# A change to a kernel

A Trainium2 kernel in Tile for eight cores. Each change is traced through the code before it is run; then its result is given, and at the end why.

## The inputs

From the reference program:

~~~python
kernel_name = 'mk_recurrent_d1_jaxref_r8_b58ba0'
_drawn_inputs = setup_float32
def setup_float32(seed: int=0):
    np.random.seed(seed)
    _w = jnp.asarray
    def _L0_attn_setup():
        import jax, jax.numpy as jnp
        import numpy as np
        EMBED_DIM = 256
        NUM_HEADS = 32
        HEAD_DIM = EMBED_DIM // NUM_HEADS
        BATCH = 2
        SEQ_LEN = 256
        key = jax.random.key(0)
        ks = jax.random.split(key, 5)
        scale = 1.0 / np.sqrt(EMBED_DIM)
        x = jax.random.normal(ks[0], (BATCH, SEQ_LEN, EMBED_DIM), dtype=jnp.float32)
        Wq = jax.random.normal(ks[1], (EMBED_DIM, EMBED_DIM), dtype=jnp.float32) * scale
        Wk = jax.random.normal(ks[2], (EMBED_DIM, EMBED_DIM), dtype=jnp.float32) * scale
        Wv = jax.random.normal(ks[3], (EMBED_DIM, EMBED_DIM), dtype=jnp.float32) * scale
        Wo = jax.random.normal(ks[4], (EMBED_DIM, EMBED_DIM), dtype=jnp.float32) * scale
        return {'x': x, 'Wq': Wq, 'Wk': Wk, 'Wv': Wv, 'Wo': Wo}
    _L0_attn_in = _L0_attn_setup()
    def _L0_ffn_setup():
        import jax, jax.numpy as jnp
        import numpy as np
        N_GROUP = 8
        TOPK_GROUP = 3
        TOP_K = 6
        ROUTED_SCALE = 1.0
        key = jax.random.key(0)
        ks = jax.random.split(key, 8)
        B, S, H, I, E = (2, 256, 256, 128, 32)
        SI = 2 * I
        s = 0.02
        return {'hidden_states': jax.random.normal(ks[0], (B, S, H), jnp.float32), 'gate_weight': jax.random.normal(ks[1], (E, H), jnp.float32) * s, 'w1': jax.random.normal(ks[2], (E, I, H), jnp.float32) * s, 'w2': jax.random.normal(ks[3], (E, H, I), jnp.float32) * s, 'w3': jax.random.normal(ks[4], (E, I, H), jnp.float32) * s, 'sw1': jax.random.normal(ks[5], (SI, H), jnp.float32) * s, 'sw2': jax.random.normal(ks[6], (H, SI), jnp.float32) * s, 'sw3': jax.random.normal(ks[7], (SI, H), jnp.float32) * s}
    _L0_ffn_in = _L0_ffn_setup()
    _d = {'L0_attn_x': _L0_attn_in['x'], 'L0_attn_Wq': _L0_attn_in['Wq'], 'L0_attn_Wk': _L0_attn_in['Wk'], 'L0_attn_Wv': _L0_attn_in['Wv'], 'L0_attn_Wo': _L0_attn_in['Wo'], 'L0_ffn_gate_weight': _L0_ffn_in['gate_weight'], 'L0_ffn_w1': _L0_ffn_in['w1'], 'L0_ffn_w2': _L0_ffn_in['w2'], 'L0_ffn_w3': _L0_ffn_in['w3'], 'L0_ffn_sw1': _L0_ffn_in['sw1'], 'L0_ffn_sw2': _L0_ffn_in['sw2'], 'L0_ffn_sw3': _L0_ffn_in['sw3']}
    _x0 = _d['L0_attn_x']
    _d['L0_attn_x'] = jax.random.normal(jax.random.fold_in(jax.random.key(0), 1), (8, 512, 256), dtype=_x0.dtype)
    del _x0
    return _d
def setup_float32(seed=0):
    import zlib
    import numpy as np
    out = dict(_drawn_inputs(seed))
    spreads = {}
    factors = {'L0_attn_Wq': 7.196,
     'L0_attn_Wk': 7.267,
     'L0_attn_Wv': 7.167,
     'L0_attn_Wo': 7.189,
     'L0_ffn_gate_weight': 8.0,
     'L0_ffn_w1': 8.0,
     'L0_ffn_w2': 8.0,
     'L0_ffn_w3': 8.0,
     'L0_ffn_sw1': 7.606,
     'L0_ffn_sw2': 7.551,
     'L0_ffn_sw3': 7.53}
    for name, (base, spread) in spreads.items():
        noise = np.random.default_rng([zlib.crc32(name.encode()), seed]).standard_normal(out[name].shape)
        drawn = base * np.exp(spread * noise) if base else spread * noise
        out[name] = jnp.asarray(drawn.astype(out[name].dtype))
    for name, factor in factors.items():
        out[name] = (out[name] * factor).astype(out[name].dtype)
    return out
def setup_inputs():
    return {k: jnp.asarray(v).astype(jnp.bfloat16) for k, v in setup_float32(0).items()}
~~~

## The kernel

This version passes the check below.

~~~python
import numpy as np
import concourse.bass as bass
import concourse.tile as tile
from concourse import mybir
from concourse.masks import make_identity
BF = mybir.dt.bfloat16
F32 = mybir.dt.float32
F32R = mybir.dt.float32r
ALU = mybir.AluOpType
ACT = mybir.ActivationFunctionType
X = mybir.AxisListType.X
GROUPS = [list(range(8))]
ALL = ("core_a", "core_b", "hbm")
def input_shard_spec():
    return {
        "L0_attn_x": (ALL, None, None),
        "L0_ffn_w1": (ALL, None, None),
        "L0_ffn_w2": (ALL, None, None),
        "L0_ffn_w3": (ALL, None, None),
        "L0_ffn_sw1": (ALL, None),
        "L0_ffn_sw2": (ALL, None),
        "L0_ffn_sw3": (ALL, None),
        "L0_attn_Wv": (ALL, None),
    }
ENG = mybir.EngineType
NTANH = 3
def kernel(tc: tile.TileContext, ins: dict, outs: list) -> None:
    nc = tc.nc
    with tc.manual_schedule(engines={ENG.PE, ENG.Activation, ENG.DVE, ENG.Pool, ENG.SP}):
        _body(tc, nc, ins, outs[0])
def _body(tc, nc, ins, out):
    from contextlib import ExitStack
    x_d = ins["L0_attn_x"]
    act = nc.scalar.activation
    ISC = float(1.0 / np.sqrt(8.0))
    V, P_, T = nc.vector, nc.gpsimd, nc.tensor
    with ExitStack() as st:
        sb = st.enter_context(tc.sbuf_pool(name="sb", bufs=1))
        wk = st.enter_context(tc.sbuf_pool(name="wk", bufs=3))
        dr = st.enter_context(tc.tile_pool(name="dr", bufs=1, space=bass.MemoryType.DRAM))
        ps_m = st.enter_context(tc.psum_pool(name="ps_m", bufs=2))
        ps_h = st.enter_context(tc.psum_pool(name="ps_h", bufs=2))
        ps_y = st.enter_context(tc.psum_pool(name="ps_y", bufs=2))
        def S(name, shape, dt=BF):
            return sb.tile(shape, dt, name=name)
        gw = S("gw", [32, 256])
        xb = S("xb", [128, 4, 256])
        w1n = S("w1n", [128, 4, 256])
        w3n = S("w3n", [128, 4, 256])
        w2n = S("w2n", [128, 4, 2, 128])
        wq, wkk, wo = [S(n, [128, 2, 256]) for n in ("wq", "wkk", "wo")]
        sw1, sw3, sw2, wv = [S(n, [32, 256]) for n in ("sw1", "sw3", "sw2", "wv")]
        ones = S("ones", [128, 128])
        ident = S("ident", [128, 128])
        identr = S("identr", [128, 128], F32R)
        zer = S("zer", [128, 256])
        scr = S("scr", [128, 1], F32)
        epst = S("epst", [128, 1], F32)
        wsend = S("wsend", [128, 4, 768])
        wa0 = S("wa0", [128, 8, 512])
        wb0 = S("wb0", [128, 8, 256])
        wall = [None] + [S(f"wall{c}", [128, 8, 768]) for c in range(1, 4)]
        ssend = S("ssend", [128, 8, 32])
        sall = S("sall", [128, 8, 8, 32])
        shT = S("shT", [128, 8, 256])
        cebc = S("cebc", [128, 32, 512])
        s_sb = S("s_sb", [128, 4, 256])
        pieces = [(0, 2), (2, 1), (3, 1)]
        osb = [S(f"osb{i}", [128, n, 256]) for i, (j0, n) in enumerate(pieces)]
        oall = [S(f"oall{i}", [128, 8, n, 256]) for i, (j0, n) in enumerate(pieces)]
        ld = nc.sync.dma_start
        nc.scalar.dma_start(out=gw[:], in_=ins["L0_ffn_gate_weight"][:, :])
        ld(out=xb[:], in_=x_d[0, :, :].rearrange("(p j) e -> p j e", j=4))
        w1v = ins["L0_ffn_w1"].rearrange("e i h -> i e h")
        w3v = ins["L0_ffn_w3"].rearrange("e i h -> i e h")
        w2v = ins["L0_ffn_w2"].rearrange("e (k p) i -> p e k i", p=128)
        def ldw(ld, a, b):
            ld(out=w1n[:, a:b], in_=w1v[:, a:b])
            ld(out=w3n[:, a:b], in_=w3v[:, a:b])
            for e in range(a, b):
                ld(out=w2n[:, e], in_=w2v[:, e])
        def ldk(t, key):
            ld(out=t[:], in_=ins[key].rearrange("(k p) f -> p k f", p=128))
        ldw(ld, 0, 1)
        ldk(wkk, "L0_attn_Wk")
        ldk(wq, "L0_attn_Wq")
        ldw(ld, 1, 2)
        for t, key in ((sw1, "L0_ffn_sw1"), (sw3, "L0_ffn_sw3"), (sw2, "L0_ffn_sw2"), (wv, "L0_attn_Wv")):
            ld(out=t[:], in_=ins[key][:, :])
        ldw(ld, 2, 4)
        ldk(wo, "L0_attn_Wo")
        cc = st.enter_context(tc.collective(
            replica_groups=GROUPS, shared_outs=[w[:] for w in [wa0, wb0, sall] + wall[1:] + oall], sems=10))
        V.memset(zer[:], 0.0)
        V.memset(scr[:], 1.0)
        V.memset(ones[:], 1.0)
        V.memset(epst[:], 1e-5)
        act(out=scr[:], in_=scr[:], func=ACT.Sqrt)
        make_identity(nc, ident[:])
        P_.tensor_copy(out=identr[:], in_=ident[:])
        wps = ps_m.tile([128, 256], F32, name="wps", tag="m")
        def warm(n, wps):
            for _ in range(n):
                T.matmul(wps[:], zer[:, 0:128], zer[:], start=True, stop=True)
        warm(10, wps)
        rr = [0]
        def hp(shape, dt, name):
            rr[0] += 1
            k = rr[0] % 3
            if k == 0:
                return ps_m.tile(shape, dt, name=name, tag="m")
            return ps_h.tile(shape, dt, name=name, tag=("h1", "h3")[k - 1])
        def cp(eng, o, i):
            if eng is nc.scalar:
                eng.copy(out=o, in_=i)
            else:
                eng.tensor_copy(out=o, in_=i)
        def transposes(blocks, dst, eng, name, alloc=None):
            n = len(blocks)
            w = blocks[0].shape[0]
            p = (alloc or hp)([128, n, w], BF, name)
            for q, b in enumerate(blocks):
                T.transpose(p[:, q, :], b, ident[:w, :w])
            cp(eng, dst, p[:])
        def mp(shape, dt, name):
            return ps_m.tile(shape, dt, name=name, tag="m")
        def yp(shape, dt, name):
            return ps_y.tile(shape, dt, name=name, tag="y")
        gT = S("gT", [128, 2, 32])
        xrT = S("xrT", [128, 2, 512])
        for k in range(2):
            transposes([xb[:, j, k * 128 : (k + 1) * 128] for j in range(4)],
                       xrT[:, k, :].rearrange("p (j t) -> p j t", j=4), nc.scalar, f"xrp{k}")
            if k == 0:
                transposes([gw[:, q * 128 : (q + 1) * 128] for q in range(2)], gT[:], nc.scalar, "gTp")
        st6 = S("st6", [128, 4, 6], F32)
        mv = S("mv", [128, 4, 2], F32)
        for j in range(4):
            V.bn_stats(out=st6[:, j, :], in_=xb[:, j, :])
        for j in range(4):
            V.bn_aggr(out=mv[:, j, :], in_=st6[:, j, :])
        rstd = S("rstd", [128, 4], F32)
        std = S("std", [128, 4], F32)
        act(out=std[:], in_=mv[:, :, 1], func=ACT.Sqrt, bias=epst[:])
        def wblocks(c):
            b = [w1n[:, c, k * 128 : (k + 1) * 128] for k in range(2)]
            b += [w3n[:, c, k * 128 : (k + 1) * 128] for k in range(2)]
            return b + [w2n[:, c, k, :] for k in range(2)]
        def weights(c, eng, alloc=None):
            transposes(wblocks(c), wsend[:, c, :].rearrange("p (q i) -> p q i", q=6), eng, f"wp{c}", alloc)
        winc = [None] * 6
        def wsendout(c):
            dst, src = {0: (wa0, wsend[:, 0, 0:512]), 4: (wb0, wsend[:, 0, 512:768]),
                        5: (sall, ssend[:].rearrange("p q i -> p (q i)"))}.get(c) or (wall[c], wsend[:, c, :])
            d = dst[:].rearrange("p r q i -> p r (q i)") if c == 5 else dst[:]
            winc[c] = cc.remote_dma_broadcast_einops(d, src, remote_sem=cc.sems[c], repeat="R p f -> S p R f")
        def wwait(c):
            dst = {0: wa0, 4: wb0, 5: sall}.get(c) or wall[c]
            cc.wait_inc(cc.sems[c], winc[c], acquire=[dst[:]])
            if c == 5:
                P_.tensor_copy(out=shT[:].rearrange("p q (r i) -> p q r i", r=8),
                               in_=sall[:].rearrange("p r q i -> p q r i"))
        xc = S("xc", [128, 3, 256], F32)
        P_.tensor_tensor(out=xc[:], in0=xb[:, 1:4, :], in1=mv[:, 1:4, 0:1].to_broadcast([128, 3, 256]),
                         op=ALU.subtract)
        b0 = wblocks(0)
        transposes(b0[:4], wsend[:, 0, 0:512].rearrange("p (q i) -> p q i", q=4), nc.vector, "wp0a")
        transposes(b0[4:], wsend[:, 0, 512:768].rearrange("p (q i) -> p q i", q=2), nc.scalar, "wp0b")
        act(out=scr[:], in_=scr[:], func=ACT.Exp)
        wsendout(0)
        wsendout(4)
        lg_ps = hp([128, 5, 32], F32, "lg_ps")
        for k in range(2):
            T.matmul(lg_ps[:, 4, :], ones[:], gT[:, k, :], start=(k == 0), stop=(k == 1))
        for j in range(4):
            for k in range(2):
                T.matmul(lg_ps[:, j, :], xrT[:, k, j * 128 : (j + 1) * 128], gT[:, k, :],
                         start=(k == 0), stop=(k == 1))
        w1_ps = yp([128, 6, 128], BF, "w1_ps")
        for q, b in enumerate(wblocks(1)):
            T.transpose(w1_ps[:, q, :], b, ident[:])
        wps2 = yp([128, 256], F32, "wps2")
        warm(18, wps2)
        V.reciprocal(out=rstd[:], in_=std[:])
        nmr = S("nmr", [128, 4], F32)
        V.scalar_tensor_tensor(out=nmr[:], in0=mv[:, :, 0], scalar=-1.0, in1=rstd[:], op0=ALU.mult, op1=ALU.mult)
        mg = S("mg", [128, 4, 32], F32)
        V.tensor_tensor(out=mg[:], in0=lg_ps[:, 4:5, :].to_broadcast([128, 4, 32]),
                        in1=mv[:, :, 0:1].to_broadcast([128, 4, 32]), op=ALU.mult)
        xnr = S("xnr", [128, 4, 256], F32R)
        xnT = S("xnT", [128, 2, 512])
        P_.tensor_tensor(out=xnr[:, 1:4, :], in0=xc[:], in1=rstd[:, 1:4].unsqueeze(2).to_broadcast([128, 3, 256]),
                         op=ALU.mult)
        wq32 = S("wq32", [128, 2, 256], F32R)
        wk32 = S("wk32", [128, 2, 256], F32R)
        P_.tensor_copy(out=wk32[:], in_=wkk[:])
        P_.tensor_copy(out=wq32[:], in_=wq[:])
        L = S("L", [128, 4, 32], F32)
        V.tensor_tensor(out=L[:], in0=lg_ps[:, 0:4, :], in1=mg[:], op=ALU.subtract)
        gm = S("gm", [128, 4, 8], F32)
        V.tensor_reduce(out=gm[:].rearrange("p j g -> p (j g)"),
                        in_=L[:].rearrange("p j (g q) -> p (j g) q", q=4), axis=X, op=ALU.max)
        g8 = S("g8", [128, 4, 8], F32)
        for j in range(4):
            V.max(out=g8[:, j, :], in_=gm[:, j, :])
        ex = S("ex", [128, 4, 32], F32)
        nb = S("nb", [128, 4], F32)
        V.scalar_tensor_tensor(out=nb[:], in0=g8[:, :, 0], scalar=-1.0, in1=rstd[:], op0=ALU.mult, op1=ALU.mult)
        zz = S("zz", [128, 4], F32)
        def xnr_act(j):
            act(out=xnr[:, j, :], in_=xb[:, j, :], func=ACT.Identity, bias=nmr[:, j : j + 1], scale=rstd[:, j : j + 1])
        xnr_act(0)
        for j in range(4):
            act(out=ex[:, j, :], in_=L[:, j, :], func=ACT.Exp, bias=nb[:, j : j + 1], scale=rstd[:, j : j + 1],
                accum_out=zz[:, j : j + 1])
        ind = S("ind", [128, 4, 8], F32)
        V.tensor_tensor(out=ind[:], in0=gm[:], in1=g8[:, :, 2:3].to_broadcast([128, 4, 8]), op=ALU.is_lt)
        ml = S("ml", [128, 4, 32], F32)
        V.scalar_tensor_tensor(
            out=ml[:].rearrange("p j (g q) -> p (j g) q", q=4),
            in0=ind[:].rearrange("p j g -> p (j g)").unsqueeze(2).to_broadcast([128, 32, 4]),
            scalar=-1e30, in1=L[:].rearrange("p j (g q) -> p (j g) q", q=4), op0=ALU.mult, op1=ALU.add)
        m8 = S("m8", [128, 4, 8], F32)
        for j in range(4):
            V.max(out=m8[:, j, :], in_=ml[:, j, :])
        sel = S("sel", [128, 4, 32], F32)
        V.tensor_tensor(out=sel[:], in0=ml[:], in1=m8[:, :, 5:6].to_broadcast([128, 4, 32]), op=ALU.is_ge)
        for k in range(2):
            xp = hp([128, 4, 128], F32R, f"xnp{k}")
            for j in range(4):
                T.transpose(xp[:, j, :], xnr[:, j, k * 128 : (k + 1) * 128], identr[:])
            cp((nc.vector, nc.scalar)[k], xnT[:, k, :].rearrange("p (j t) -> p j t", j=4), xp[:])
        V.tensor_tensor(out=sel[:], in0=sel[:], in1=ex[:], op=ALU.mult)
        ss = S("ss", [128, 4], F32)
        V.tensor_reduce(out=ss[:], in_=sel[:], axis=X, op=ALU.add)
        den = S("den", [128, 4], F32)
        V.scalar_tensor_tensor(out=den[:], in0=zz[:], scalar=1e-20, in1=ss[:], op0=ALU.mult, op1=ALU.add)
        V.reciprocal(out=den[:], in_=den[:])
        comb = S("comb", [128, 4, 32])
        V.tensor_tensor(out=comb[:].rearrange("p j (c r) -> p j r c", r=8),
                        in0=sel[:].rearrange("p j (r c) -> p j r c", c=4),
                        in1=den[:].unsqueeze(2).unsqueeze(3).to_broadcast([128, 4, 8, 4]), op=ALU.mult)
        cp(nc.vector, wsend[:, 1, :].rearrange("p (q i) -> p q i", q=6), w1_ps[:])
        wsendout(1)
        G = S("G", [128, 2, 256], F32R)
        G_ps = yp([128, 2, 256], F32, "G_ps")
        for eb in range(2):
            for j in range(4):
                T.matmul(G_ps[:, eb, :], xnr[:, j, eb * 128 : (eb + 1) * 128], xnr[:, j, :],
                         start=(j == 0), stop=(j == 3))
        M = S("M", [128, 2, 256], F32R)
        A = S("A", [128, 2, 256])
        smax = S("smax", [128, 2], F32)
        zrow = S("zrow", [128, 2], F32)
        cT = S("cT", [32, 4, 128])
        ce_d = dr.tile([32, 512], BF, name="ce_d")
        def e_ce():
            cT_ps = mp([32, 4, 128], BF, "cT_ps")
            for j in range(4):
                T.transpose(cT_ps[:, j, :], comb[:, j, :], ident[:])
            V.tensor_copy(out=cT[:], in_=cT_ps[:])
            ld(out=ce_d[:], in_=cT[:].rearrange("e j t -> e (j t)"))
            for lo, hi in ((8, 12), (12, 20)):
                ld(out=cebc[:, lo:hi, 0:256], in_=ce_d[lo:hi, 0:256].partition_broadcast(128))
        def e_ce0b():
            nc.gpsimd.dma_start(out=cebc[:, 20:32, 0:256], in_=ce_d[20:32, 0:256].partition_broadcast(128))
        def e_ce1():
            for lo in (0, 16):
                nc.gpsimd.dma_start(out=cebc[:, lo : lo + 16, 256:512],
                                    in_=ce_d[lo : lo + 16, 256:512].partition_broadcast(128))
        att = {}
        def e_M():
            M_ps = yp([128, 2, 256], F32, "M_ps")
            for eb in range(2):
                for k in range(2):
                    T.matmul(M_ps[:, eb, :], G[:, k, eb * 128 : (eb + 1) * 128], wk32[:, k, :],
                             start=(k == 0), stop=(k == 1))
            cp(nc.scalar, M[:], M_ps[:])
        def e_S():
            S_ps = yp([128, 2, 256], F32, "S_ps")
            for eb in range(2):
                for k in range(2):
                    T.matmul(S_ps[:, eb, :], wq32[:, k, eb * 128 : (eb + 1) * 128], M[:, k, :],
                             start=(k == 0), stop=(k == 1))
            V.tensor_reduce(out=smax[:], in_=S_ps[:], axis=X, op=ALU.max)
            V.tensor_scalar(out=smax[:], in0=smax[:], scalar1=-ISC, scalar2=None, op0=ALU.mult)
            att["S"] = S_ps
        def e_exp():
            S_ps = att["S"]
            for eb in range(2):
                act(out=A[:, eb, :], in_=S_ps[:, eb, :], func=ACT.Exp, bias=smax[:, eb : eb + 1], scale=ISC,
                    accum_out=zrow[:, eb : eb + 1])
        def e_shared():
            s_ps = mp([128, 8, 32], BF, "ssp")
            for q in range(8):
                src = (sw1, sw3, sw2, wv)[q // 2]
                T.transpose(s_ps[:, q, :], src[:, (q % 2) * 128 : (q % 2 + 1) * 128], ident[:32, :32])
            cp(nc.scalar, ssend[:], s_ps[:])
            wsendout(5)
        def ce_pe(step):
            n = 2 * step
            cps = mp([128, 2, 256], F32, "cps")
            for q in range(2):
                for j in range(2):
                    T.matmul(cps[:, q, j * 128 : (j + 1) * 128],
                             comb[:, j, n + q : n + q + 1].to_broadcast([128, 128]), ident[:], start=True, stop=True)
            act(out=cebc[:, n : n + 2, 0:256], in_=cps[:], func=ACT.Copy, scale=0.5 if step < NTANH else 1.0)
        SH = -1
        def units(piece, step):
            if step == SH:
                return [([shT[:, k, q * 128 : (q + 1) * 128] for k in range(2)],
                         [shT[:, 2 + k, q * 128 : (q + 1) * 128] for k in range(2)],
                         shT[:, 4 + q, :]) for q in range(2)], None
            per = 2 if pieces[piece][1] == 2 else 4
            n0 = step * per
            r = []
            for n in range(n0, n0 + per):
                w = wall[n // 8][:, n % 8, :] if n >= 8 else wa0[:, n, :]
                r.append(([w[:, k * 128 : (k + 1) * 128] for k in range(2)],
                          [w[:, 256 + k * 128 : 256 + (k + 1) * 128] for k in range(2)],
                          w[:, 512:768] if n >= 8 else wb0[:, n, :]))
            return r, n0
        def front(piece, step):
            j0, nt = pieces[piece]
            t0, nk = j0 * 128, nt * 128
            us, n0 = units(piece, step)
            nu = len(us)
            h1 = ps_h.tile([128, nu, nk], F32, name="h1", tag="h1")
            h3 = ps_h.tile([128, nu, nk], F32, name="h3", tag="h3")
            for q, (a, b, _) in enumerate(us):
                for k in range(2):
                    T.matmul(h1[:, q, :], a[k], xnT[:, k, t0 : t0 + nk], start=(k == 0), stop=(k == 1))
            for q, (a, b, _) in enumerate(us):
                for k in range(2):
                    T.matmul(h3[:, q, :], b[k], xnT[:, k, t0 : t0 + nk], start=(k == 0), stop=(k == 1))
            g = wk.tile([128, nu, nk], BF, name="g", tag="g")
            h = wk.tile([128, nu, nk], BF, name="h", tag="h")
            tanh = piece == 0 and 0 <= step < NTANH
            if tanh:
                th = wk.tile([128, nu, nk], F32, name="th", tag="th")
                act(out=th[:], in_=h1[:], func=ACT.Tanh, scale=0.5)
            else:
                act(out=g[:], in_=h1[:], func=ACT.Silu)
            for f in mid.get((piece, step), []):
                f()
            if n0 is None:
                V.tensor_tensor(out=h[:], in0=h3[:], in1=g[:], op=ALU.mult)
            else:
                u = wk.tile([128, nu, nk], BF, name="u", tag="u")
                V.tensor_tensor(out=u[:], in0=h3[:], in1=cebc[:, n0 : n0 + nu, t0 : t0 + nk], op=ALU.mult)
                if tanh:
                    V.scalar_tensor_tensor(out=g[:], in0=th[:], scalar=1.0, in1=h1[:], op0=ALU.add, op1=ALU.mult)
                V.tensor_tensor(out=h[:], in0=u[:], in1=g[:], op=ALU.mult)
            return h
        ys = [None] * 3
        A0 = list(range(16))
        orders = [A0[:13] + [SH] + A0[13:], [0, 1, 2, SH, 3, 4, 5, 6, 7], [0, 1, 2, 3, 4, 5, 6, 7, SH]]
        oinc = [None] * 3
        def back(piece, step, h):
            us, _ = units(piece, step)
            nt = pieces[piece][1]
            first, lst = step == orders[piece][0], step == orders[piece][-1]
            if first:
                ys[piece] = ps_y.tile([128, nt, 256], F32, name="y", tag="y")
            for q in range(len(us)):
                for jj in range(nt):
                    T.matmul(ys[piece][:, jj, :], h[:, q, jj * 128 : (jj + 1) * 128], us[q][2],
                             start=(first and q == 0 and jj == 0),
                             stop=(lst and q == len(us) - 1), skip_group_check=True)
        parts = [[(0, 128)], [(0, 128)], [(0, 64), (64, 128)]]
        osem = [6, 7, 8]
        def finish(piece):
            j0, nt = pieces[piece]
            gl = wk.tile([128, nt, 256], BF, name="gl", tag="gl")
            act(out=gl[:], in_=ys[piece][:], func=ACT.Silu)
            z = wk.tile([128, nt, 256], BF, name="z", tag="z")
            V.tensor_tensor(out=z[:], in0=gl[:], in1=s_sb[:, j0 : j0 + nt, :], op=ALU.mult)
            V.tensor_tensor(out=osb[piece][:], in0=z[:], in1=xb[:, j0 : j0 + nt, :], op=ALU.add)
            oinc[piece] = []
            for i, (a, b) in enumerate(parts[piece]):
                oinc[piece].append(cc.remote_dma_broadcast_einops(
                    oall[piece][a:b], osb[piece][a:b], remote_sem=cc.sems[osem[piece] + i],
                    repeat="R p a f -> S p R a f"))
        wos = S("wos", [128, 2, 256])
        P = S("P", [128, 2, 256])
        Rt = S("Rt", [128, 2, 256])
        def e_wos():
            V.reciprocal(out=zrow[:], in_=zrow[:])
            for eb in range(2):
                V.tensor_scalar(out=wos[:, eb, :], in0=wo[:, eb, :], scalar1=zrow[:, eb : eb + 1],
                                scalar2=None, op0=ALU.mult)
        def e_P():
            P_ps = mp([128, 2, 256], F32, "P_ps")
            for fb in range(2):
                for k in range(2):
                    T.matmul(P_ps[:, fb, :], A[:, k, fb * 128 : (fb + 1) * 128], wos[:, k, :],
                             start=(k == 0), stop=(k == 1))
            cp(nc.scalar, P[:], P_ps[:])
        def e_R():
            R_ps = mp([128, 2, 256], F32, "R_ps")
            for eb in range(2):
                for k in range(2):
                    T.matmul(R_ps[:, eb, :], shT[:, 6 + k, eb * 128 : (eb + 1) * 128], P[:, k, :], start=(k == 0), stop=(k == 1))
            cp(nc.scalar, Rt[:], R_ps[:])
        def e_s(jp):
            s_ps = mp([128, 2, 256], F32, "s_ps")
            for jj in range(2):
                for k in range(2):
                    j = jp * 2 + jj
                    T.matmul(s_ps[:, jj, :], xnT[:, k, j * 128 : (j + 1) * 128], Rt[:, k, :],
                             start=(k == 0), stop=(k == 1))
            cp(nc.scalar, s_sb[:, jp * 2 : jp * 2 + 2, :], s_ps[:])
        cp(nc.scalar, G[:], G_ps[:])
        wwait(0)
        wwait(4)
        mid = {(0, 0): [lambda: ce_pe(0)]}
        hooks = {
            0: [e_ce, e_M, e_shared, lambda: ce_pe(1)],
            1: [e_S, lambda: ce_pe(2)],
            2: [e_exp, lambda: ce_pe(3), lambda: wwait(1)],
            3: [lambda: weights(2, nc.scalar, mp), lambda: wsendout(2), e_ce0b, e_wos],
            4: [lambda: weights(3, nc.scalar, mp), lambda: wsendout(3)],
            5: [e_ce1, lambda: wwait(2)],
            6: [e_P],
            8: [lambda: wwait(3), lambda: wwait(5)],
            13: [e_R],
            14: [lambda: e_s(0)],
            15: [lambda: e_s(1)],
        }
        pend, done = [], []
        def pop():
            piece, step, h = pend.pop(0)
            back(piece, step, h)
            if step == orders[piece][-1]:
                done.append(piece)
        for piece in range(3):
            for step in orders[piece]:
                h = front(piece, step)
                if done:
                    finish(done.pop())
                pend.append((piece, step, h))
                keep = 2 if (piece, step) == (2, 6) else 1
                while len(pend) > keep:
                    pop()
                if piece == 0:
                    for f in hooks.get(step, []):
                        f()
        while pend:
            pop()
        finish(done.pop())
        ov = out.rearrange("r (p j) e -> p r j e", j=4)
        for i, (j0, nt) in enumerate(pieces):
            for q, (a, b) in enumerate(parts[i]):
                cc.wait_inc(cc.sems[osem[i] + q], oinc[i][q], acquire=[oall[i][a:b]])
                ld(out=ov[a:b, :, j0 : j0 + nt, :], in_=oall[i][a:b])
~~~

## The check

Each version is built for the chip and then run in the instruction-level simulator with its race detector on. The run must end, and the outputs must be finite and agree with the reference within bounds. A version can fail by a data race, a semaphore race, a deadlock, NaN or inf, wrong values, a read of memory that it has not written, or a refusal by the build. The simulator fills memory that was never written with NaN and refuses most reads of bytes that still belong to an earlier tile. Tile gives a tile its slot at its first write; tiles of one tag take their slots in the order in which the code first writes them, while other ready work may be reordered; a deadlock over slots is found when the kernel is built.

## Change 1, to the kernel above

~~~diff
--- before.py
+++ after.py
@@ -291,7 +291,7 @@
                 act(out=A[:, eb, :], in_=S_ps[:, eb, :], func=ACT.Exp, bias=smax[:, eb : eb + 1], scale=ISC,
                     accum_out=zrow[:, eb : eb + 1])
         def e_shared():
-            s_ps = mp([128, 8, 32], BF, "ssp")
+            s_ps = yp([128, 8, 32], BF, "ssp")
             for q in range(8):
                 src = (sw1, sw3, sw2, wv)[q // 2]
                 T.transpose(s_ps[:, q, :], src[:, (q % 2) * 128 : (q % 2 + 1) * 128], ident[:32, :32])
@@ -374,8 +374,9 @@
             gl = wk.tile([128, nt, 256], BF, name="gl", tag="gl")
             act(out=gl[:], in_=ys[piece][:], func=ACT.Silu)
             z = wk.tile([128, nt, 256], BF, name="z", tag="z")
-            V.tensor_tensor(out=z[:], in0=gl[:], in1=s_sb[:, j0 : j0 + nt, :], op=ALU.mult)
-            V.tensor_tensor(out=osb[piece][:], in0=z[:], in1=xb[:, j0 : j0 + nt, :], op=ALU.add)
+            eng = V if piece == 2 else P_
+            eng.tensor_tensor(out=z[:], in0=gl[:], in1=s_sb[:, j0 : j0 + nt, :], op=ALU.mult)
+            eng.tensor_tensor(out=osb[piece][:], in0=z[:], in1=xb[:, j0 : j0 + nt, :], op=ALU.add)
             oinc[piece] = []
             for i, (a, b) in enumerate(parts[piece]):
                 oinc[piece].append(cc.remote_dma_broadcast_einops(
@@ -415,14 +416,14 @@
         wwait(4)
         mid = {(0, 0): [lambda: ce_pe(0)]}
         hooks = {
-            0: [e_ce, e_M, e_shared, lambda: ce_pe(1)],
-            1: [e_S, lambda: ce_pe(2)],
+            0: [e_ce, e_M, lambda: ce_pe(1)],
+            1: [e_S, e_shared, lambda: ce_pe(2)],
             2: [e_exp, lambda: ce_pe(3), lambda: wwait(1)],
             3: [lambda: weights(2, nc.scalar, mp), lambda: wsendout(2), e_ce0b, e_wos],
-            4: [lambda: weights(3, nc.scalar, mp), lambda: wsendout(3)],
-            5: [e_ce1, lambda: wwait(2)],
-            6: [e_P],
-            8: [lambda: wwait(3), lambda: wwait(5)],
+            5: [e_P],
+            6: [lambda: weights(3, nc.scalar, mp), lambda: wsendout(3)],
+            7: [e_ce1, lambda: wwait(2)],
+            8: [lambda: wwait(5), lambda: wwait(3)],
             13: [e_R],
             14: [lambda: e_s(0)],
             15: [lambda: e_s(1)],
@@ -439,7 +440,7 @@
                 if done:
                     finish(done.pop())
                 pend.append((piece, step, h))
-                keep = 2 if (piece, step) == (2, 6) else 1
+                keep = 2 if (piece, step) == (2, 6) or (piece < 2 and step == SH) else 1
                 while len(pend) > keep:
                     pop()
                 if piece == 0:
~~~

### Trace

1. The diff, in order.
 - `e_shared`: the tile `s_ps` ("ssp", [128, 8, 32] BF, 512 bytes per partition) moves from `mp` (pool `ps_m`, tag "m") to `yp` (pool `ps_y`, tag "y", `bufs=2`).
 - `finish`: for pieces 0 and 1 the two `tensor_tensor` calls move from `V` to `P_`; buffers `gl`, `z`, `s_sb`, `osb`, `xb`.
 - Hooks: `e_shared` goes from step 0 to step 1, after `e_S`; `e_P` from 6 to 5; `weights(3)`/`wsendout(3)` from 4 to 6; `e_ce1`/`wwait(2)` from 5 to 7; at 8 `wwait(5)` now precedes `wwait(3)`.
 - `keep`: 2 also at the `SH` step of pieces 0 and 1, touching tag "h" of `wk` (`bufs=3`).

2. Tag "y", in the order of first writes. Before the loop come `w1_ps`, `wps2` and `G_ps`. Hook 0 runs `e_M`, so `M_ps` comes next. `wps2` has no reader, so its slot is free once its warm matmuls are done.

3. Step 0 of piece 0: `front(0,0)`, then `pend` holds one entry and nothing pops. Step 1: `front(0,1)`, `pend` holds two, so `pop` runs `back(0,0)`. There `first` is true and `ys[0]` is first written in tag "y". It takes the slot that `M_ps` did not take. Its last reader is `act(out=gl[:], in_=ys[piece][:]...)` in `finish(0)`, which is called at step (1,1). The slot of `ys[0]` is held from here through all of piece 0.

4. Hook 1 then runs `e_S`. `S_ps` takes the other slot after `cp(nc.scalar, M[:], M_ps[:])`. It is read by the `tensor_reduce` into `smax`, and it is kept: `att["S"] = S_ps`. Its last readers are the two `act(out=A[:, eb, :], in_=S_ps[:, eb, :]...)` in `e_exp`, which is in hook 2.

5. Next in hook 1 is `e_shared`. Question: where does "ssp" get a slot? Both slots are occupied, one by `ys[0]` and the other by `S_ps`. The earliest release is that of `S_ps`, after `e_exp`. The first `T.transpose(s_ps[:, q, :], ...)` must therefore wait for the two Exp activations on ScalarE.

6. Does that wait close a cycle? On ScalarE the code issues `cp(nc.scalar, ssend[:], s_ps[:])` inside `e_shared`, then the `act` of `ce_pe(2)`, then the Tanh of `front(0,2)`, and only then the Exps of `e_exp`. The copy into `ssend` needs the transposes. The transposes need the slot of `S_ps`. That slot needs the Exps, which stand behind the copy in the same queue. The Trainium skill's PSUM page says the ScalarE queue is strict FIFO, so the later Exps cannot overtake the blocked copy once queued in this order.

7. Could the order in the queue differ from the order in the code? `tc.manual_schedule(engines={ENG.PE, ENG.Activation, ENG.DVE, ENG.Pool, ENG.SP})` names Activation and PE, which reads as the written order being kept on them. Its definition is not printed. If ready work could still be lifted, the Exps need only `S_ps` and `smax`, and hoisting them ahead of the copy would break the cycle. That is the one way out.

8. PE has the same difficulty. In written order the transposes of `e_shared` stand before the `cps` matmuls of `ce_pe(2)` and the h1 matmuls of step 2. The Tanh of step 2, ahead of the Exps on ScalarE, needs those h1 matmuls. This is a second path to the same cycle. In the old code "ssp" was in tag "m", where each earlier tile is read by a copy written just after it, so no slot waited on a later hook.

9. `finish` on `P_`: `gl`, `s_sb`, `z`, `xb` and `osb` are all SBUF, and `ys` is still read by `act`. GpSimd therefore touches no PSUM. `s_sb` is written by `e_s(0)` and `e_s(1)` in hooks 14 and 15, before `finish(0)`. Tile orders those accesses, so this is legal.

10. Moved waits. `wall[2]` is first read at n = 16, step 8; `wwait(2)` is in hook 7, which precedes `front(0,8)`. `wall[3]` is first read at n = 24, step 12; `wwait(3)` is in hook 8. `shT` comes from `wwait(5)` in hook 8 and is read at `SH`, after step 12, and in `e_R` at 13. Each wait uses its own `cc.sems[c]`, so swapping 5 and 3 mixes no counts.

11. `e_P` at 5 needs `wos` (hook 3) and `A` (hook 2); both are earlier. `weights(3)` at 6 fills `wsend[:, 3, :]` before its `wsendout(3)`. `e_ce1` at 7 fills columns 256:512 of `cebc`, first read in piece 1. The DMA of `e_ce0b` for experts 20 to 31 is unmoved, and step 10 is its first reader.

12. `keep` at `SH` of piece 0: after `front(0,SH)` `pend` holds steps 12 and SH. `front(0,13)` then writes a third `h`, which fits `bufs=3`, and two pops follow. Step 14 finds only one pending. Piece 1 runs likewise with 2, SH and 3. The first and last steps, hence `start` and `stop`, keep their places. No slot shortage arises here.

13. Weighing: the Pool work, the moved waits and `keep` hold. The fault is the third live tile in a two-slot tag: `ys[0]` and `S_ps` are live while "ssp" waits, and its reader blocks the Exps that would free a slot. With the order kept as written this is certain on every timing and should be found when the kernel is built. The remaining doubt is whether the scheduler may lift `e_exp`.

Verdict before the run: it deadlocks (chance of passing: 10 in 100).

### Result

The version deadlocked.

~~~text
concourse.bass_interp.DeadlockException: Deadlock detected!
Tile ssp_434 (needed by I-435, InstMatmult from kernel.py::297) is waiting for a slot of tag 'y' of pool 'ps_y' (bufs=2); all of that tag's slots are held by S_ps_427, y_422.
If the tiles on a line above must be live at the same time, raise bufs= for their tag or give some of them another tag.
Core 0, ins I-436, InstMatmult from kernel.py::297 deadlocked waiting for instruction I-435, InstMatmult from kernel.py::297 to start in instruction I-436
Core 0, ins I-437, InstMatmult from kernel.py::297 deadlocked waiting for instruction I-436, InstMatmult from kernel.py::297 to start in instruction I-437
Core 0, ins I-439, InstMatmult from kernel.py::297 deadlocked waiting for instruction I-437, InstMatmult from kernels/tile_own_3
~~~

## Trying a fix

Steps 5 and 6 found it: ssp_434, needed by I-435, the line 297 transpose, waits for tag "y" (bufs=2), held by y_422 (ys[0]) and S_ps_427. The message's last line is cut. The repair must queue `e_exp` before `e_shared`; hook 2 does so and keeps `yp`.

~~~diff
--- before.py
+++ after.py
@@ -418,6 +418,6 @@
         hooks = {
             0: [e_ce, e_M, lambda: ce_pe(1)],
-            1: [e_S, e_shared, lambda: ce_pe(2)],
-            2: [e_exp, lambda: ce_pe(3), lambda: wwait(1)],
+            1: [e_S, lambda: ce_pe(2)],
+            2: [e_exp, e_shared, lambda: ce_pe(3), lambda: wwait(1)],
             3: [lambda: weights(2, nc.scalar, mp), lambda: wsendout(2), e_ce0b, e_wos],
             5: [e_P],
~~~

With both Exps queued before the transposes and the `ssend` copy, the slot of `S_ps` frees without needing "ssp". That copy then frees the slot long before `ys[1]` wants one, and `ys[2]` can follow `finish(0)`. The send still precedes `wsendout(2)` and the use of `shT`. The three live "h" tiles fit `bufs=3`. What remains is a fault in the Pool `finish` or the moved hooks that the deadlock hid, which seems unlikely. Chance of passing: 90 in 100.

The patched version passed the check.

The run confirms that the slot cycle is gone and the change's other hunks pass with it; none was tested alone, and the patched version was not run on a chip. The patch cures the fault, giving up the place of `e_shared` in hook 1: its transposes and send now follow the Exps. "The repair must queue `e_exp` before `e_shared`" is too strong: `mp` for "ssp" would also avoid this wait.

## Why change 1 failed

The rule is the check's: a tile gets its slot at its first write, and a deadlock over slots is found when the kernel is built. When a tag's slots are all held by live tiles, at least one must be freed by work that neither stands behind the new tile's own instructions in an engine's kept order nor depends on them. Before the change "ssp" was in tag "m" of `ps_m`, where the tiles ahead of it wait on no later hook.

On a chip. The build stops while the instructions are being ordered, so no program exists and nothing reaches a chip.

On a chip. The build stops while the instructions are being ordered, so no program exists and nothing reaches a chip.

The trace in hindsight. Steps 3 to 6 decided it.

Step 8 has a false side remark: in tag "m" "each earlier tile is read by a copy written just after it". `lg_ps` is the sixth `hp` call, so it lies in "m", and it is read by the `mg` and `L` `tensor_tensor` calls, while `wps` has no reader. The conclusion stands, since none of these waits on a later hook.

Step 7 rested on the unprinted `manual_schedule`; the failing result settles that the Exps were not lifted ahead. The patched version passed with the Pool work, the other moved hooks and `keep` as steps 9 to 12 traced them.

To carry over. When a PSUM tile moves to another tag or to another place in the order, list the tiles of its tag still live at its first write. If they fill the tag's slots, at least one slot must be released by work that neither stands behind the new tile's own instructions in an engine's kept order nor depends on them, directly or through another engine.
